# A change to a kernel

A Trainium2 kernel in Tile for eight cores. Each change is traced through the code before it is run; then its result is given, and at the end why.

## The inputs

From the reference program:

~~~python
kernel_name = 'mk_decoder_preln_d1_seqx_r8_3f6fa4'
~~~

The reference program's inputs, by name, type and shape, before any split over the cores:

~~~text
x: bfloat16 [16, 256, 128]
ctx_1024: bfloat16 [16, 64, 128]
L0_attn_Wq: bfloat16 [128, 128]
L0_attn_Wk: bfloat16 [128, 128]
L0_attn_Wv: bfloat16 [128, 128]
L0_attn_Wo: bfloat16 [128, 128]
L0_attn_gamma: bfloat16 [128]
L0_attn_beta: bfloat16 [128]
L0_xattn_Wk: bfloat16 [128, 128]
L0_xattn_Wv: bfloat16 [128, 128]
L0_xattn_bv: bfloat16 [128]
L0_xattn_Wq: bfloat16 [128, 128]
L0_xattn_bq: bfloat16 [128]
L0_xattn_Wo: bfloat16 [128, 128]
L0_xattn_bo: bfloat16 [128]
L0_ffn_Wr: bfloat16 [128, 8]
L0_ffn_br: bfloat16 [8]
L0_ffn_W1: bfloat16 [8, 128, 512]
L0_ffn_b1: bfloat16 [8, 512]
L0_ffn_W2: bfloat16 [8, 512, 128]
L0_ffn_b2: bfloat16 [8, 128]
~~~

## The kernel

This version passes the check below.

~~~python
import math
from contextlib import nullcontext
from concourse import mybir
from concourse.libnrt import PhysicalAddress, get_dma_mask_from_physical, logical_to_physical_core_id
from concourse.masks import make_identity
BF = mybir.dt.bfloat16
I32 = mybir.dt.int32
HIGH = 1e25
F32 = mybir.dt.float32
ALU = mybir.AluOpType
ACT = mybir.ActivationFunctionType
AX = mybir.AxisListType
_C8 = ("core_a", "core_b", "hbm")
def input_shard_spec():
    return {"x": (_C8, None, None), "ctx_1024": (_C8, None, None)}
def kernel(tc, ins, outs):
    nc = tc.nc
    out = outs[0]
    from contextlib import ExitStack
    with ExitStack() as es:
        const = es.enter_context(tc.sbuf_pool(name="const", bufs=1))
        work = es.enter_context(tc.sbuf_pool(name="work", bufs=2))
        hp = es.enter_context(tc.sbuf_pool(name="hp", bufs=6))
        psb = es.enter_context(tc.psum_pool(name="psb", bufs=2))
        psa = es.enter_context(tc.psum_pool(name="psa", bufs=2))
        psm = es.enter_context(tc.psum_pool(name="psm", bufs=1))
        alt = es.enter_context(tc.sbuf_pool(name="alt", bufs=2))
        chk = const.tile([128, 2, 34, 1], F32, name="chk")
        turn = [0]
        def mmb(b):
            def alloc(shape, dt=F32):
                return psm.tile(shape, dt, name="mm%d" % b, tag="mm%d" % b, bufs=1)
            return alloc
        def mm(shape, dt=F32):
            turn[0] ^= 1
            return mmb(turn[0])(shape, dt)
        def acc(shape, dt=F32):
            return psa.tile(shape, dt, name="acc", tag="acc")
        def vcopy(o, i):
            nc.vector.tensor_copy(o, i)
        def acopy(o, i):
            nc.scalar.copy(o, i)
        zt = const.tile([128, 128], BF, name="zt")
        nc.vector.memset(zt[:], 0.0)
        ident = const.tile([128, 128], BF, name="ident")
        make_identity(nc, ident[:])
        ones = const.tile([1, 128], BF, name="ones")
        nc.vector.memset(ones[:], 1.0)
        eps = const.tile([128, 1], F32, name="eps")
        nc.vector.memset(eps[:], 1e-5)
        vxs = [const.tile([128, 2, 16, 9], BF, name="vx%d" % b) for b in range(2)]
        vx1one = vxs[1][:, 0, :, 8]
        xn3 = const.tile([128, 4, 128], BF, name="xn3")
        for b in range(2):
            nc.vector.memset(vxs[b][:, :, :, 8:9], 1.0)
        nc.vector.memset(xn3[:, :, 0:1], 1.0)
        vo = const.tile([128, 2, 129], BF, name="vo")
        nc.gpsimd.memset(vo[:], 0.0)
        for b in range(2):
            nc.gpsimd.memset(vo[64 * b : 64 * b + 64, b, 128:129], 1.0)
        halves = [const.tile([128, 8, 256], BF, name="every%d" % g) for g in range(2)]
        for t in halves:
            nc.vector.memset(t[:], 0.0)
        everys = [halves[n // 2][64 * (n % 2) : 64 * (n % 2) + 64] for n in range(4)]
        flags = const.tile([1, 8, 16], BF, name="flags")
        with tc.block(schedule_with_timeline_sim=True):
            nc.scalar.preload_act_table_set("natural_log_exp_and_others")
            x_sb = const.tile([128, 4, 128], BF, name="x_sb")
            for g in range(2):
                nc.sync.dma_start(out=x_sb[:, 2 * g : 2 * g + 2, :], in_=ins["x"][:, 128 * g : 128 * g + 128, :].rearrange("b q d -> q b d"))
            xp = const.tile([128, 4, 128], BF, name="xp")
            wraw = {}
            def load_w(k, eng):
                wt = const.tile([128, 128], BF, name="raw_" + k)
                eng.dma_start(out=wt[:], in_=ins["L0_" + k][:, :])
                wraw[k] = wt
            load_w("attn_Wk", nc.scalar)
            load_w("attn_Wq", nc.sync)
            load_w("attn_Wv", nc.scalar)
            load_w("xattn_Wv", nc.scalar)
            ctx_sb = const.tile([128, 128], BF, name="ctx_sb")
            nc.sync.dma_start(out=ctx_sb[:], in_=ins["ctx_1024"].rearrange("b s d -> (b s) d"))
            load_w("xattn_Wk", nc.sync)
            load_w("xattn_Wq", nc.sync)
            load_w("attn_Wo", nc.sync)
            for g in range(2):
                for j in range(2):
                    nc.sync.dma_start(
                        out=xp[64 * j : 64 * j + 64, 2 * g : 2 * g + 2, :],
                        in_=ins["x"][:, 128 * g + j : 128 * g + 128 : 2, :].rearrange("b q d -> q b d"),
                    )
            load_w("xattn_Wo", nc.sync)
            def colvec(k):
                t = const.tile([128, 1], BF, name="c_" + k)
                nc.gpsimd.dma_start(out=t[:], in_=ins["L0_" + k].rearrange("(p o) -> p o", o=1))
                return t
            gam = colvec("attn_gamma")
            bet = colvec("attn_beta")
            bq = colvec("xattn_bq")
            bv = colvec("xattn_bv")
            bo = const.tile([1, 128], BF, name="bo")
            nc.gpsimd.dma_start(out=bo[:], in_=ins["L0_xattn_bo"].rearrange("(o p) -> o p", o=1))
            w1 = const.tile([128, 8, 512], BF, name="w1")
            w1r = const.tile([128, 8, 512], BF, name="w1r")
            w2 = const.tile([128, 8, 4, 128], BF, name="w2")
            wr = const.tile([128, 8], BF, name="wr")
            wrr = const.tile([128, 8], BF, name="wrr")
            b2 = const.tile([8, 128], BF, name="b2")
            nc.sync.dma_start(out=wr[:], in_=ins["L0_ffn_Wr"][:, :])
            nc.sync.dma_start(out=wrr[:], in_=ins["L0_ffn_Wr"][0:1, :].to_broadcast([128, 8]))
            nc.sync.dma_start(out=b2[:], in_=ins["L0_ffn_b2"][:, :])
            for h in range(2):
                s = slice(4 * h, 4 * h + 4)
                nc.sync.dma_start(out=w1[:, s, :], in_=ins["L0_ffn_W1"][s].rearrange("e d f -> d e f"))
                nc.sync.dma_start(
                    out=w1r[:, s, :], in_=ins["L0_ffn_W1"][s, 0:1].rearrange("e d f -> d e f").to_broadcast([128, 4, 512])
                )
                nc.sync.dma_start(out=w2[:, s, :, :], in_=ins["L0_ffn_W2"][s].rearrange("e (p k) d -> p e k d", k=4))
            hm = const.tile([128, 4], F32, name="hm")
            nc.vector.tensor_reduce(hm[:], ident[:].rearrange("p (g j w) -> p j g w", g=4, j=4), axis=AX.XY, op=ALU.add)
            kdiv = const.tile([128, 8], F32, name="kdiv")
            for k in range(8):
                nc.gpsimd.memset(kdiv[:, k : k + 1], 1.0 / (k + 1))
            mhalf = const.tile([128, 2], F32, name="mhalf")
            nc.gpsimd.memset(mhalf[:], -0.5)
            nc.gpsimd.tensor_tensor(mhalf[:], kdiv[:, 3:5], mhalf[:], op=ALU.pow)
            nc.gpsimd.memset(mhalf[:], -0.5)
            smask = const.tile([128, 32], F32, name="smask")
            nc.gpsimd.memset(smask[:], 1.0)
            nc.gpsimd.memset(smask[:, 0::8], 0.0)
            tri = const.tile([128, 128], BF, name="tri")
            nc.gpsimd.memset(tri[:], 1.0)
            nc.gpsimd.affine_select(
                out=tri[:], in_=tri[:], pattern=[[1, 2], [2, 64]], compare_op=ALU.is_ge, fill=0.0, base=0, channel_multiplier=-1
            )
            cmat = const.tile([128, 128], BF, name="cmat")
            nc.vector.tensor_scalar(cmat[:], ident[:], -1.0 / 128.0, None, op0=ALU.add)
            sel = const.tile([8, 4, 128], BF, name="sel")
            nc.vector.tensor_copy(sel[:], ident[0:8, 4:8].unsqueeze(2).to_broadcast([8, 4, 128]))
            betb = const.tile([128, 128], BF, name="betb")
            nc.gpsimd.tensor_copy(betb[:], bet[:].to_broadcast([128, 128]))
            def big2w(shape, dt):
                return psb.tile(shape, dt, name="big", tag="big")
            def transposed(src, pool=mm):
                p = pool([128, 128], BF)
                nc.tensor.transpose(p[:], src, ident[:])
                return p
            def wT(k, perm=False, ev=vcopy, pool=mm):
                p = transposed(wraw[k][:], pool)
                t = const.tile([128, 128], BF, name="T_" + k)
                if perm:
                    ev(t[:].rearrange("p (h d) -> p h d", h=16), p[:].rearrange("p (d h) -> p h d", h=16))
                else:
                    ev(t[:], p[:])
                return t
            def stats(src, name, pool):
                st = work.tile([128, 2, 6], F32, name="st_" + name)
                mv = work.tile([128, 2, 2], F32, name="mv_" + name)
                rs = work.tile([128, 2], F32, name="rs_" + name)
                for i in range(2):
                    nc.vector.bn_stats(st[:, i, :], src(i))
                    nc.vector.bn_aggr(mv[:, i, :], st[:, i, :])
                if not pool:
                    nc.scalar.activation(rs[:], mv[:, :, 1], ACT.Ln, bias=eps[:])
                    nc.scalar.activation(rs[:], rs[:], ACT.Exp, scale=-0.5)
                else:
                    ve = work.tile([128, 2], F32, name="ve_" + name)
                    vlast[name] = nc.vector.tensor_scalar(ve[:], mv[:, :, 1], 1e-5, None, op0=ALU.add)
                    nc.gpsimd.tensor_tensor(rs[:], ve[:], mhalf[:], op=ALU.pow)
                return mv, rs
            def apply_ln(dst, src, mv, rs, i):
                nc.vector.tensor_scalar(dst, src, mv[:, i, 0:1], rs[:, i : i + 1], op0=ALU.subtract, op1=ALU.mult)
            def to_T(srcs, name, mm, ev=vcopy):
                dst = work.tile([128, 256], BF, name="T_" + name)
                p = mm([128, 256], BF)
                for i in range(2):
                    plast["T"] = nc.tensor.transpose(p[:, i * 128 : (i + 1) * 128], srcs(i), ident[:])
                ev(dst[:], p[:])
                return dst
            W = {}
            roots, clamps, slast, plast = {}, {}, {}, {}
            kTs, qms, vlast = {}, {}, {}
            def ln1(b):
                xn1 = work.tile([128, 2, 128], BF, name="xn1")
                mv, rs = stats(lambda i: x_sb[:, 2 * b + i, :], "x1", False)
                for i in range(2):
                    apply_ln(xn1[:, i, :], x_sb[:, 2 * b + i, :], mv, rs, i)
                return to_T(lambda i: xn1[:, i, :], "x1", mm)
            def qkv_proj(g, xT):
                xq = xT[:].rearrange("p (b q j) -> p b j q", b=2, j=2)
                kT = work.tile([128, 2, 128], BF, name="kT")
                qm = work.tile([128, 4, 256], BF, name="qm")
                qb = work.tile([128, 256], BF, name="qb")
                pk = mm([128, 256])
                nc.tensor.matmul(pk[:], lhsT=W["kT"][:], rhs=xT[:], start=True, stop=True)
                pq = mm([128, 256])
                nc.tensor.matmul(pq[:], lhsT=W["qT"][:], rhs=xq, start=True, stop=True)
                vcopy(kT[:].rearrange("p b t -> p (b t)"), pk[:])
                if g == 0:
                    for j in range(2):
                        nc.scalar.activation(qm[:, j, :], pq[:], ACT.Copy, scale=hm[:, j : j + 1])
                qev = nc.vector.tensor_copy(qb[:], pq[:])
                for j in range(2 if g == 0 else 0, 4):
                    qev = nc.vector.tensor_scalar(qm[:, j, :], qb[:], hm[:, j : j + 1], None, op0=ALU.mult)
                pv = acc([128, 2, 128])
                for b in range(2):
                    nc.tensor.matmul(pv[:, b, :], lhsT=xT[:, b * 128 : (b + 1) * 128], rhs=W["vT"][:], start=True, stop=True)
                with tc.issue_after(qev.ins):
                    vlast[g] = nc.vector.tensor_copy(vxs[g][:, :, :, 0:8], pv[:].rearrange("p t (h d) -> p t h d", d=8))
                kTs[g], qms[g] = kT, qm
            def attn(g, hooks=(), safe=False):
                pv = acc([128, 2, 16, 9])
                hooks = list(hooks)
                scs = {}
                if g == 0:
                    steps = [
                        [[(4 * (2 * w + v) + j, b, 0) for b in range(2) for j in js] for v in range(2)]
                        for w, js in ((0, (0,)), (1, (0, 1)), (0, (1, 2)), (1, (2, 3)), (0, (3,)))
                    ]
                else:
                    steps = [
                        [[(4 * (2 * w + v) + j, b, s) for s in (1, 0) for j in (jj, jj + 1)] for v in range(2)]
                        for jj in (0, 2) for w in range(2) for b in range(2)
                    ]
                def scores(n):
                    sc = psb.tile([128, 2, 4, 128], F32, name="big", tag="big")
                    w = len(steps[n][0])
                    at = 0
                    while at < w:
                        h, b, s = steps[n][0][at]
                        m = 2 if at + 1 < w and steps[n][0][at + 1][1:] == (b, s) else 1
                        for u in range(2):
                            h = steps[n][u][at][0]
                            r = slice(32 * (h // 4), 32 * (h // 4) + 32)
                            slast[g] = nc.tensor.matmul(
                                sc[:, u, at : at + m, :], lhsT=kTs[s][r, b, :],
                                rhs=qms[g][r, h % 4 : h % 4 + m, b * 128 : (b + 1) * 128], start=True, stop=True,
                            )
                        at += m
                    scs[n] = sc
                def pv_of(n, pt):
                    for u in range(2):
                        for at, (h, b, s) in enumerate(steps[n][u]):
                            if s == g:
                                nc.tensor.matmul(pv[:, b, h, :], lhsT=pt[:, u, at, :], rhs=vxs[g][:, b, h, :], start=True, stop=(g == 0))
                                if g == 1:
                                    nc.tensor.matmul(pv[:, b, h, :], lhsT=pt[:, u, at + 2, :], rhs=vxs[0][:, b, h, :], start=False, stop=True)
                def probs(pt, n):
                    for u in range(2):
                        for at, (h, b, s) in enumerate(steps[n][u]):
                            if s != g:
                                continue
                            r = slice(32 * (h // 4), 32 * (h // 4) + 32)
                            p = mm([128, 2, 128])
                            for s2 in range(g + 1):
                                nc.tensor.matmul(
                                    p[:, s2, :], lhsT=qms[g][r, h % 4, b * 128 : (b + 1) * 128], rhs=kTs[s2][r, b, :], start=True, stop=True
                                )
                            z = alt.tile([128, 2, 128], F32, name="z")
                            if g == 1:
                                vcopy(z[:, 0, :], p[:, 0, :])
                            nc.vector.tensor_tensor(z[:, g, :], p[:, g, :], hide[:], op=ALU.add)
                            zf = z[:, 0 : g + 1, :].rearrange("p s t -> p (s t)")
                            top = alt.tile([128, 1], F32, name="top")
                            nc.vector.tensor_reduce(top[:], zf, axis=AX.X, op=ALU.max)
                            nc.vector.tensor_scalar(zf, zf, top[:], None, op0=ALU.subtract)
                            pr = alt.tile([128, 2, 128], BF, name="pr")
                            nc.scalar.activation(pr[:, 0 : g + 1, :], z[:, 0 : g + 1, :], ACT.Exp, scale=1.0 / math.sqrt(8.0))
                            for s2 in range(g + 1):
                                vcopy(pt[:, u, at + (2 if s2 < g else 0), :], transposed(pr[:, s2, :])[:])
                if not safe:
                    scores(0)
                    scores(1)
                for n in range(len(steps)):
                    pt = hp.tile([128, 2, 4, 128], BF, name="pt", tag="pt", bufs=8)
                    w = len(steps[n][0])
                    if safe:
                        probs(pt, n)
                        pv_of(n, pt)
                        continue
                    nc.scalar.activation(pt[:, :, 0:w], scs.pop(n)[:, :, 0:w], ACT.Exp, scale=1.0 / math.sqrt(8.0))
                    for u in range(2):
                        nd = w if g == 0 else 2
                        dg = pt[:, u, 0:nd]
                        if u == 1:
                            nc.vector.tensor_tensor(dg, dg, tri[:].unsqueeze(1).to_broadcast([128, nd, 128]), op=ALU.mult)
                        else:
                            nc.gpsimd.affine_select(
                                out=dg, in_=dg, pattern=[[0, nd], [1, 2], [2, 64]], compare_op=ALU.is_ge,
                                fill=0.0, base=0, channel_multiplier=-1,
                            )
                    if hooks:
                        hooks.pop(0)()
                    if n + 2 < len(steps):
                        scores(n + 2)
                    pv_of(n, pt)
                assert not hooks
                rsum = chk[:, g, 0:32, :].rearrange("p (i h) o -> p i h o", i=2)
                if safe:
                    rsum = alt.tile([128, 2, 16, 1], F32, name="rsum")[:]
                qkv = work.tile([128, 2, 128], BF, name="qkv")
                nc.vector.reciprocal(rsum, pv[:, :, :, 8:9])
                vlast["qkv"] = nc.vector.tensor_tensor(
                    qkv[:].rearrange("p i (h d) -> p i h d", d=8), pv[:, :, :, 0:8], rsum.to_broadcast([128, 2, 16, 8]), op=ALU.mult
                )
                return qkv
            sc2 = 1.0 / math.sqrt(128.0)
            def chain(b, qkv, safe=False, hook=None):
                mm = mmb(b)
                qT = to_T(lambda i: qkv[:, i, :], "q", mm, acopy if b == 1 else vcopy)
                mv, rs = stats(lambda i: qkv[:, i, :], "q", b == 0)
                plast["q", b] = plast["T"]
                if hook:
                    hook()
                x2 = work.tile([128, 2, 128], F32, name="x2")
                p = mm([128, 2, 128])
                for i in range(2):
                    plast["x2", b] = nc.tensor.matmul(p[:, i, :], lhsT=qT[:, i * 128 : (i + 1) * 128], rhs=W["wc"][:], start=True, stop=True)
                for i in range(2):
                    nc.vector.scalar_tensor_tensor(
                        x2[:, i, :], p[:, i, :], rs[:, i : i + 1], W["xb"][:, 2 * b + i, :], op0=ALU.mult, op1=ALU.add
                    )
                mv, rs = stats(lambda i: x2[:, i, :], "x2", pool=True)
                xn2 = work.tile([128, 2, 128], BF, name="xn2")
                for i in range(2):
                    apply_ln(xn2[:, i, :], x2[:, i, :], mv, rs, i)
                xn2T = to_T(lambda i: xn2[:, i, :], "x2", mm)
                px = work.tile([128, 128], BF, name="px")
                p = mm([128, 128])
                if safe:
                    for i in range(2):
                        r = slice(64 * i, 64 * i + 64)
                        nc.tensor.matmul(p[:, r], lhsT=xn2T[:, i * 128 : (i + 1) * 128], rhs=W["A"][:, r], start=True, stop=False)
                        nc.tensor.matmul(p[:, r], lhsT=bqb[:], rhs=kpT[:, r], start=False, stop=True)
                    z = alt.tile([128, 2, 64], F32, name="zx")
                    top = alt.tile([128, 2], F32, name="topx")
                    nc.vector.tensor_reduce(top[:], p[:].rearrange("p (b s) -> p b s", b=2), axis=AX.X, op=ALU.max)
                    for i in range(2):
                        nc.vector.tensor_scalar(z[:, i, :], p[:, 64 * i : 64 * i + 64], top[:, i : i + 1], None, op0=ALU.subtract)
                    pr = alt.tile([128, 128], BF, name="prx")
                    nc.scalar.activation(pr[:], z[:].rearrange("p b s -> p (b s)"), ACT.Exp, scale=sc2)
                    vcopy(px[:], transposed(pr[:], mm)[:])
                else:
                    for i in range(2):
                        r = slice(64 * i, 64 * i + 64)
                        nc.tensor.matmul(p[r, :], lhsT=W["A"][:, r], rhs=xn2T[:, i * 128 : (i + 1) * 128], start=True, stop=True)
                    nc.scalar.activation(px[:], p[:], ACT.Exp, scale=sc2, bias=W["cb"][:])
                x3 = work.tile([128, 2, 128], F32, name="x3")
                pv = mm([128, 2, 129])
                plast["pv", b] = nc.tensor.matmul(pv[:], lhsT=px[:], rhs=vo[:], start=True, stop=True)
                rx = alt.tile([128, 2, 1], F32, name="rx")[:] if safe else chk[:, b, 32:34, :]
                nc.vector.reciprocal(rx, pv[:, :, 128:129])
                for i in range(2):
                    nc.vector.scalar_tensor_tensor(x3[:, i, :], pv[:, i, 0:128], rx[:, i, :], x2[:, i, :], op0=ALU.mult, op1=ALU.add)
                mv, rs = stats(lambda i: x3[:, i, :], "x3", b == 1)
                for i in range(2):
                    apply_ln(xn3[:, 2 * b + i, 1:128], x3[:, i, 1:128], mv, rs, i)
                xn3T = to_T(lambda i: xn3[:, 2 * b + i, :], "x3", mm, acopy if b == 0 else vcopy)
                plast["x3", b] = plast["T"]
                return x3, xn3T
            def gates(b, xn3T):
                mm = mmb(b)
                pr = mm([128, 2, 8])
                for i in range(2):
                    nc.tensor.matmul(pr[:, i, :], lhsT=xn3T[:, i * 128 : (i + 1) * 128], rhs=wr[:], start=True, stop=True)
                sh = [128, 2, 8]
                v = nc.vector
                zs = work.tile(sh, F32, name="zs")
                for i in range(2):
                    v.max(zs[:, i, :], pr[:, i, :])
                cz = work.tile([128, 2, 2, 8], F32, name="cz")
                cs = work.tile([128, 2, 2, 8], F32, name="cs")
                zo = work.tile(sh, F32, name="zo")
                top = zs[:, :, 0:1].to_broadcast(sh)
                v.tensor_tensor(cz[:, 0], zs[:], top, op=ALU.subtract)
                v.tensor_tensor(cz[:, 1], cz[:, 0], cz[:, 0], op=ALU.mult)
                v.tensor_tensor(zo[:], pr[:], top, op=ALU.subtract)
                v.tensor_tensor_scan(
                    cs[:].rearrange("p q i k -> p (q i k)"), smask[:], cz[:].rearrange("p q i k -> p (q i k)"), 0.0, op0=ALU.mult, op1=ALU.add
                )
                kd = kdiv[:].rearrange("p (o k) -> p o k", o=1).to_broadcast(sh)
                mean = work.tile(sh, F32, name="mean")
                dk = work.tile(sh, F32, name="dk")
                dl = work.tile(sh, F32, name="dl")
                v.tensor_tensor(mean[:], cs[:, 0], kd, op=ALU.mult)
                v.scalar_tensor_tensor(dk[:], cs[:, 1], -4.0, kd, op0=ALU.add, op1=ALU.mult)
                v.tensor_tensor(dl[:], mean[:], mean[:], op=ALU.mult)
                v.tensor_tensor(dl[:], dl[:], dk[:], op=ALU.subtract)
                clamps[b] = v.tensor_scalar(dl[:], dl[:], 1e-18, None, op0=ALU.max)
                nc.scalar.activation(dl[:], dl[:], ACT.Ln)
                roots[b] = nc.scalar.activation(dl[:], dl[:], ACT.Exp, scale=0.5)
                off = work.tile(sh, F32, name="off")
                sup = work.tile(sh, F32, name="sup")
                ts = work.tile([128, 2, 1], F32, name="ts")
                v.tensor_tensor(off[:], mean[:], cz[:, 0], op=ALU.subtract)
                v.tensor_scalar(mean[:], mean[:], 4.0, None, op0=ALU.add)
                v.tensor_tensor(sup[:], dl[:], off[:], op=ALU.is_ge)
                v.tensor_tensor(mean[:], mean[:], dl[:], op=ALU.subtract)
                v.tensor_tensor(sup[:], sup[:], mean[:], op=ALU.mult)
                v.tensor_reduce(ts[:, :, 0], sup[:], axis=AX.X, op=ALU.max)
                v.scalar_tensor_tensor(zo[:], zo[:], 4.0, ts[:].to_broadcast(sh), op0=ALU.add, op1=ALU.subtract)
                for i in range(2):
                    v.scalar_tensor_tensor(zo[:, i], zo[:, i], 0.0, zo[:, i], op0=ALU.max, op1=ALU.mult, accum_out=ts[:, i])
                gb = work.tile(sh, BF, name="gb")
                g = gb if b == 0 else work.tile(sh, F32, name="g")
                v.scalar_tensor_tensor(sup[:], ts[:].to_broadcast(sh), 1e-9, zo[:], op0=ALU.mult, op1=ALU.is_lt)
                clamps["g"] = v.reciprocal(ts[:], ts[:])
                for i in range(2):
                    v.scalar_tensor_tensor(g[:, i], zo[:, i], ts[:, i], sup[:, i], op0=ALU.mult, op1=ALU.mult)
                if b == 1:
                    vcopy(gb[:], g[:])
                pg = mm([8, 256], BF)
                for i in range(2):
                    nc.tensor.transpose(pg[:, i * 128 : (i + 1) * 128], gb[:, i, :], ident[:])
                gT = work.tile([8, 256], BF, name="gT")
                vcopy(gT[:], pg[:])
                return g, gT
            def ffn0(x3, xn3T, g, gT, safe=False):
                ob = work.tile([128, 2, 128], BF, name="ob")
                hts, st = {}, {}
                def up(e):
                    ph = psb.tile([128, 4, 256], F32, name="big", tag="big")
                    for k in range(4):
                        nc.tensor.matmul(ph[:, k, :], lhsT=w1[:, e, k::4], rhs=xn3T[:], start=True, stop=True)
                    hts[e] = hp.tile([128, 4, 256], BF, name="ht", tag="ht", bufs=12)
                    with tc.issue_after(roots[0].ins) if e == 2 and not safe else nullcontext():
                        nc.scalar.activation(hts[e][:], ph[:], ACT.Relu)
                def gate(e):
                    yg = hp.tile([128, 2, 128], BF, name="yg", tag="yg", bufs=8)
                    with tc.issue_after(clamps[1].ins) if e >= 4 and not safe else nullcontext():
                        nc.vector.tensor_tensor(yg[:], st["y", e][:], g[:, :, e : e + 1].to_broadcast([128, 2, 128]), op=ALU.mult)
                    o = ob[:] if e == 7 else hp.tile([128, 2, 128], F32, name="sum", tag="sum", bufs=5)[:]
                    nc.gpsimd.tensor_tensor(o, yg[:], st["sum"], op=ALU.add)
                    st["sum"] = o
                def down(e):
                    ht = hts.pop(e)
                    if e % 2 == 0:
                        st["y"] = acc([128, 2, 2, 128])
                    yy = st["y", e] = st["y"][:, e % 2]
                    for i in range(2):
                        for k in range(4):
                            nc.tensor.matmul(
                                yy[:, i, :], lhsT=ht[:, k, i * 128 : (i + 1) * 128], rhs=w2[:, e, k, :], start=(k == 0), stop=(k == 3)
                            )
                up(0)
                up(1)
                yield ob
                for e in range(8):
                    if e + 2 < 8:
                        up(e + 2)
                    down(e)
                    if e == 1:
                        p = mmb(0)([128, 2, 128])
                        for i in range(2):
                            nc.tensor.matmul(p[:, i, :], lhsT=gT[:, i * 128 : (i + 1) * 128], rhs=b2[:], start=True, stop=True)
                        o = hp.tile([128, 2, 128], F32, name="sum", tag="sum", bufs=5)
                        nc.vector.tensor_tensor(o[:], p[:], x3[:], op=ALU.add)
                        st["sum"] = o[:]
                    if e % 2 == 1:
                        gate(e - 1)
                        gate(e)
                    yield ob
            def ffn1(x3, xn3T, g, gT, safe=False):
                obs = [work.tile([128, 128], BF, name="ob1%d" % i) for i in range(2)]
                hts = {}
                xg = work.tile([128, 4, 128], BF, name="xg")
                sums, odd, late = [x3[:, i, :] for i in range(2)], [None], [None]
                def total():
                    return hp.tile([128, 128], F32, name="sum1", tag="sum1", bufs=8)
                def up(n):
                    i, q = divmod(n, 4)
                    ph = psb.tile([128, 2, 4, 128], F32, name="big", tag="big")
                    for j in range(2):
                        for k in range(4):
                            nc.tensor.matmul(
                                ph[:, j, k, :], lhsT=w1[:, 2 * q + j, k::4], rhs=xg[:, 2 * q + j - 4, :] if n >= 6 else xn3T[:, i * 128 : (i + 1) * 128], start=True, stop=True
                            )
                    hts[n] = hp.tile([128, 2, 4, 128], BF, name="ht", tag="ht", bufs=12)
                    with tc.issue_after(roots[1].ins) if n == 1 and not safe else nullcontext():
                        nc.scalar.activation(hts[n][:], ph[:], ACT.Relu)
                def step(n):
                    i, q = divmod(n, 4)
                    ht = hts.pop(n)
                    ys = []
                    if n == 3:
                        p = mmb(1)([128, 4, 128])
                        for e in range(4):
                            nc.tensor.matmul(p[:, e, :], lhsT=sel[:, e, :], rhs=gT[:, 128:256], start=True, stop=True)
                        for e in (0, 2):
                            nc.vector.tensor_tensor(
                                xg[:, e : e + 2, :], p[:, e : e + 2, :], xn3T[:, 128:256].unsqueeze(1).to_broadcast([128, 2, 128]), op=ALU.mult
                            )
                    if n >= 6:
                        if n == 6:
                            late[0] = mmb(1)([128, 128])
                            nc.tensor.matmul(late[0][:], lhsT=gT[:, 128:256], rhs=b2[:], start=True, stop=False)
                        for j in range(2):
                            for k in range(4):
                                nc.tensor.matmul(
                                    late[0][:], lhsT=ht[:, j, k, :], rhs=w2[:, 2 * q + j, k, :], start=False, stop=(n == 7 and j + k == 4)
                                )
                        if n == 7:
                            nc.vector.tensor_tensor(obs[1][:], late[0][:], sums[1], op=ALU.add)
                        return
                    for j in range(2):
                        if j == 0:
                            y = (mmb(0) if n % 3 == 2 else acc)([128, 3, 128])
                            if n == 3:
                                nc.tensor.matmul(y[:, 2, :], lhsT=gT[:, 0:128], rhs=b2[:], start=True, stop=True)
                        for k in range(4):
                            nc.tensor.matmul(y[:, j, :], lhsT=ht[:, j, k, :], rhs=w2[:, 2 * q + j, k, :], start=(k == 0), stop=(k == 3))
                        ys.append(y[:, j, :])
                        if j == 1:
                            if n == 3:
                                o = total()
                                nc.vector.tensor_tensor(o[:], y[:, 2, :], odd[0], op=ALU.add)
                                odd[0] = o[:]
                            for y1 in ys:
                                e = 2 * q + j + 1 - len(ys)
                                o = obs[i] if e == 7 else total()
                                ys = ys[1:]
                                if i == 0 and e == 7:
                                    both = total()
                                    nc.vector.tensor_tensor(both[:], sums[0], odd[0], op=ALU.add)
                                    sums[0] = both[:]
                                chain = odd if i == 0 and e in (1, 3, 5) else sums
                                if chain is odd and e == 1:
                                    nc.vector.tensor_scalar(o[:], y1, g[:, i, e : e + 1], None, op0=ALU.mult)
                                else:
                                    nc.vector.scalar_tensor_tensor(o[:], y1, g[:, i, e : e + 1], chain[i], op0=ALU.mult, op1=ALU.add)
                                chain[i] = o[:]
                up(0)
                up(1)
                yield obs
                for n in range(8):
                    if n + 2 < 8:
                        up(n + 2)
                    step(n)
                    yield obs
            W["kT"] = wT("attn_Wk", ev=acopy)
            W["qT"] = wT("attn_Wq", ev=acopy)
            xT0 = ln1(0)
            W["vT"] = wT("attn_Wv", perm=True)
            qkv_proj(0, xT0)
            xT1 = ln1(1)
            wk2T = const.tile([128, 3, 128], BF, name="wk2T")
            p = psb.tile([128, 3, 128], BF, name="big", tag="big")
            for n, src in enumerate([ctx_sb, wraw["xattn_Wk"], wraw["xattn_Wv"]]):
                nc.tensor.transpose(p[:, n, :], src[:], ident[:])
            acopy(wk2T[:], p[:])
            ctxT, k2T, v2T = (wk2T[:, n, :] for n in range(3))
            woT_f = const.tile([128, 2, 128], BF, name="woT_f")
            woT = const.tile([128, 128], BF, name="woT")
            kpT = const.tile([128, 128], BF, name="kpT")
            vT2 = const.tile([128, 128], BF, name="vT2")
            o2T = woT_f[:, 1, :]
            def prep_kv():
                p = acc([128, 2, 128], BF)
                for n, src in enumerate([wraw["attn_Wo"], wraw["xattn_Wo"]]):
                    nc.tensor.transpose(p[:, n, :], src[:], ident[:])
                vcopy(woT_f[:], p[:])
                nc.vector.tensor_scalar(woT[:], woT_f[:, 0, :], gam[:], None, op0=ALU.mult)
                p = acc([128, 2, 128])
                nc.tensor.matmul(p[:, 0, :], lhsT=k2T, rhs=ctxT, start=True, stop=True)
                nc.tensor.matmul(p[:, 1, :], lhsT=v2T, rhs=ctxT, start=True, stop=True)
                vcopy(kpT[:], p[:, 0, :])
                nc.vector.tensor_scalar(vT2[:], p[:, 1, :], bv[:], None, op0=ALU.add)
            def prep_A():
                p = mmb(0)([128, 129])
                nc.tensor.matmul(p[:, 0:128], lhsT=wraw["xattn_Wq"][:], rhs=kpT[:], start=True, stop=True)
                nc.tensor.matmul(p[:, 128:129], lhsT=kpT[:], rhs=bq[:], start=True, stop=True)
                W["A"] = const.tile([128, 128], BF, name="A")
                vcopy(W["A"][:], p[:, 0:128])
                W["cb"] = const.tile([128, 1], F32, name="cb")
                nc.vector.tensor_scalar(W["cb"][:], p[:, 128:129], sc2, None, op0=ALU.mult)
            def prep_o():
                p = mm([128, 2, 128])
                nc.tensor.matmul(p[:, 0, :], lhsT=cmat[:], rhs=woT[:], start=True, stop=True)
                nc.tensor.matmul(p[:, 1, :], lhsT=betb[:], rhs=woT_f[:, 0, :], start=True, stop=True)
                W["wc"] = const.tile([128, 128], BF, name="wc")
                vcopy(W["wc"][:], p[:, 0, :])
                W["xb"] = const.tile([128, 4, 128], F32, name="xb")
                nc.vector.tensor_tensor(W["xb"][:], p[:, 1, :].unsqueeze(1).to_broadcast([128, 4, 128]), xp[:], op=ALU.add)
            def prep_vo():
                p = mmb(1)([128, 128])
                nc.tensor.matmul(p[:], lhsT=vT2[:], rhs=o2T, start=True, stop=False)
                nc.tensor.matmul(p[:], lhsT=ones[:], rhs=bo[:], start=False, stop=True)
                vlast["vo"] = p
            def fill_vo():
                with tc.issue_after(vlast["q"].ins):
                    for b in range(2):
                        r = slice(64 * b, 64 * b + 64)
                        nc.vector.tensor_copy(vo[r, b, 0:128], vlast["vo"][r, :])
            def fold_wr():
                with tc.issue_after(vlast[1].ins):
                    nc.vector.tensor_tensor(wr[:], wr[:], wrr[:], op=ALU.subtract)
                nc.sync.dma_start(out=wr[0:1], in_=ins["L0_ffn_br"].rearrange("(o p) -> o p", o=1))
            def fold_w1(h):
                s = slice(4 * h, 4 * h + 4)
                with tc.issue_after(ve0[h].ins):
                    for e in range(4 * h, 4 * h + 4):
                        nc.vector.tensor_tensor(w1[:, e, :], w1[:, e, :], w1r[:, e, :], op=ALU.subtract)
                nc.sync.dma_start(out=w1[0:1, s], in_=ins["L0_ffn_b1"][s].rearrange("(o e) f -> o e f", o=1))
            def behind(f):
                def run():
                    with tc.issue_after(slast[0].ins):
                        f()
                return run
            qkv0 = attn(0, [behind(lambda: qkv_proj(1, xT1)), behind(prep_kv), prep_o, lambda: (prep_A(), prep_vo())])
            fold_wr()
            x3_0, xn3T_0 = chain(0, qkv0, hook=fill_vo)
            ve0 = [vlast["q"], vlast["x2"]]
            gates0 = gates(0, xn3T_0)
            qkv1 = attn(1)
            fold_w1(0)
            fold_w1(1)
            x3_1, xn3T_1 = chain(1, qkv1)
            gates1 = gates(1, xn3T_1)
            idle = psb.tile([128, 128], F32, name="big", tag="big")
            for place, count in ((None, 8), (("pv", 0), 16), (("q", 1), 8), (("x2", 1), 8), (("x3", 0), 5)):
                with tc.issue_after(plast[place].ins) if place else nullcontext():
                    for _ in range(count):
                        nc.tensor.matmul(idle[:], lhsT=zt[:], rhs=zt[:], start=True, stop=True)
            steps0 = ffn0(x3_0, xn3T_0, *gates0)
            steps1 = ffn1(x3_1, xn3T_1, *gates1)
            for _ in range(7):
                next(steps0)
            next(steps1)
            for ob0 in steps0:
                pass
            fine = work.tile([128, 68], BF, name="fine")
            flat = chk[:].rearrange("p g n o -> p (g n o)")
            low = work.tile([128, 68], F32, name="low")
            nc.gpsimd.tensor_scalar(low[:], flat, HIGH, None, op0=ALU.is_lt)
            nc.gpsimd.tensor_scalar(fine[:], flat, 1.0 / HIGH, None, op0=ALU.is_gt)
            nc.gpsimd.tensor_tensor(fine[:], fine[:], low[:], op=ALU.mult)
            okp = work.tile([128, 1], BF, name="okp")
            nc.vector.tensor_reduce(okp[:], fine[:], axis=AX.X, op=ALU.min)
            p = mmb(0)([1, 16])
            nc.tensor.matmul(p[:], lhsT=okp[:], rhs=vx1one, start=True, stop=True)
            bad = work.tile([1, 16], BF, name="bad")
            nc.vector.tensor_scalar(bad[:], p[:], 127.5, None, op0=ALU.is_lt)
            for _ in range(3):
                next(steps1)
        whole = [[t[:] for t in halves] + [flags[:]], [list(range(8))]]
        def to_first(parts, cc):
            for arm in tc.SwitchCoreId([mybir.EngineType.Pool], n=256):
                rank = arm.logical % 8
                cores = [logical_to_physical_core_id(arm.logical - rank + r, arm.node_id_4, trn_type="TRN2") for r in range(8)]
                masks = [get_dma_mask_from_physical(c, cores[0]) for c in cores]
                first = PhysicalAddress.from_phys(cores[0])
                for n, ob in parts:
                    for j in range(2):
                        cc.remote_dma(
                            everys[n][:, rank, 128 * j : 128 * j + 128], ob[64 * j : 64 * j + 64], remote_sem=cc.sems[n],
                            dma_engine_mask=masks[rank], pid=first.pnc, routing_id=first.rid,
                        )
                if rank == 0:
                    for n, ob in parts:
                        cc.wait_inc(cc.sems[n], 2 * sum(m.bit_count() for m in masks), acquire=[everys[n]])
        def store(n):
            g, i = divmod(n, 2)
            nc.sync.dma_start(
                out=out[i::2, 128 * g : 128 * g + 128, :].rearrange("r (q j) d -> q r (j d)", j=2), in_=everys[n]
            )
        with tc.collective(replica_groups=whole[1], shared_outs=whole[0], sems=5) as cc:
            to_first([(i, ob0[:, i, :]) for i in range(2)], cc)
            cc.remote_dma_broadcast_einops(flags[:], bad[:], remote_sem=cc.sems[4], repeat="R p f -> S p R f")
            cc.wait_inc(cc.sems[4], 16, acquire=[flags[:]])
            with tc.block(schedule_with_timeline_sim=True):
                obs1 = next(steps1)
            to_first([(2, obs1[0])], cc)
            for i in range(3):
                store(i)
            with tc.block(schedule_with_timeline_sim=True):
                for obs1 in steps1:
                    pass
            flag = work.tile([1, 1], I32, name="flag")
            nc.vector.tensor_reduce(flag[:], flags[:, :, 0], axis=AX.X, op=ALU.max)
            unsafe = nc.values_load(flag[0:1, 0:1], min_val=0, max_val=1)
            to_first([(3, obs1[1])], cc)
            store(3)
        with tc.If(unsafe != 0, preferred_fallthrough_block=False):
            hide = const.tile([128, 128], F32, name="hide")
            nc.gpsimd.memset(hide[:], 0.0)
            for j in range(2):
                h = hide[64 * j : 64 * j + 64, :]
                nc.gpsimd.affine_select(out=h, in_=h, pattern=[[-1, 128]], compare_op=ALU.is_ge, fill=-1e30, base=j, channel_multiplier=2)
            bqb = const.tile([128, 128], BF, name="bqb")
            vcopy(bqb[:], bq[:].to_broadcast([128, 128]))
            work = alt
            res = []
            for g, ffn in ((0, ffn0), (1, ffn1)):
                x3, xn3T = chain(g, attn(g, safe=True), safe=True)
                for ob in ffn(x3, xn3T, *gates(g, xn3T), safe=True):
                    pass
                res.append(ob)
            with tc.collective(replica_groups=whole[1], shared_outs=whole[0], sems=4) as cc:
                for n in range(4):
                    for j in range(2):
                        ob = res[0][:, n, :] if n < 2 else res[1][n - 2][:]
                        cc.remote_dma_broadcast_einops(
                            everys[n][:, :, 128 * j : 128 * j + 128], ob[64 * j : 64 * j + 64],
                            remote_sem=cc.sems[n], repeat="R p f -> S p R f",
                        )
                for n in range(4):
                    cc.wait_inc(cc.sems[n], 32, acquire=[everys[n]])
                    store(n)
~~~

## The check

Each version is built for the chip and then run in the instruction-level simulator with its race detector on. The run must end, and the outputs must be finite and agree with the reference within bounds. A version can fail by a data race, a semaphore race, a deadlock, NaN or inf, wrong values, a read of memory that it has not written, or a refusal by the build. The simulator fills memory that was never written with NaN and refuses most reads of bytes that still belong to an earlier tile. Tile gives a tile its slot at its first write; tiles of one tag take their slots in the order in which the code first writes them, while other ready work may be reordered; a deadlock over slots is found when the kernel is built.

## Change 1, to the kernel above

~~~diff
--- before.py
+++ after.py
@@ -59,8 +59,6 @@
         for b in range(2):
             nc.gpsimd.memset(vo[64 * b : 64 * b + 64, b, 128:129], 1.0)
         halves = [const.tile([128, 8, 256], BF, name="every%d" % g) for g in range(2)]
-        for t in halves:
-            nc.vector.memset(t[:], 0.0)
         everys = [halves[n // 2][64 * (n % 2) : 64 * (n % 2) + 64] for n in range(4)]
         flags = const.tile([1, 8, 16], BF, name="flags")
         with tc.block(schedule_with_timeline_sim=True):
~~~

### Trace

1. The diff has one hunk. It drops `for t in halves: nc.vector.memset(t[:], 0.0)`. It touches the two const tiles `every0` and `every1`, each [128, 8, 256] BF, 4096 bytes per partition, and so the four views `everys[0..3]`, each 64 partitions of one half. No semaphore, pool tag, shape or index is altered; two VectorE instructions go.

2. What the memset covered: every byte of both halves, on all eight cores, since the code before the collectives is the same for each core. The question is who else writes those bytes before `store(n)` reads them.

3. The writers left are in `to_first`. Each arm runs `cc.remote_dma(everys[n][:, rank, 128 * j : 128 * j + 128], ..., pid=first.pnc, routing_id=first.rid)`, with `first = PhysicalAddress.from_phys(cores[0])`. The destination core is therefore always rank 0. For n=0, rank 0 writes slice [:, 0, 0:128] and [:, 0, 128:256] of rank 0's SBUF; rank 3 writes [:, 3, :] of rank 0's SBUF; rank 7 writes [:, 7, :] of rank 0's SBUF. Eight ranks times two j of 128 columns fill 8 x 256 over 64 partitions. The same holds for n=1, 2, 3.

4. Rank 0 is thus complete without the memset. `if rank == 0:` then `cc.wait_inc(cc.sems[n], 2 * sum(m.bit_count() for m in masks), acquire=[everys[n]])` counts both transfers of each of eight senders before the read. `store(n)` on rank 0 reads landed bytes. No gap on that core.

5. Ranks 1 to 7: no remote DMA names them as destination in `to_first`, and their arms hold no wait. The only other writer of `everys` is `cc.remote_dma_broadcast_einops(everys[n][...])` under `tc.If(unsafe != 0, ...)`. That stands later in the code than the first stores, and is taken only when a flag is raised.

6. Is `store` limited to rank 0? Its body is `nc.sync.dma_start(out=out[i::2, 128 * g : 128 * g + 128, :]..., in_=everys[n])`, called in `for i in range(3): store(i)` and again as `store(3)`. Both calls stand outside the `tc.SwitchCoreId` arms and outside `if rank == 0`. All eight cores issue all four stores. On rank 1, `store(0)` reads `halves[0][0:64]`, all 8 x 256 elements, and nothing has written one of them. `store(1)` reads partitions 64 to 127 of the same tile; `store(2)` and `store(3)` do the same for `halves[1]`.

7. Could another tile's data lie there? `halves` come from `const` with bufs=1 under the names `every0` and `every1`, each allocated once, so no earlier tile of the same tag exists. The bytes are unwritten, and the simulator fills those with NaN. The stores on ranks 1 to 7 then carry NaN into `out`. Before the change they carried zeros, which were finite though not the result.

8. Slot allocation: does a tile whose first write is remote get placed? `flags` is the parallel case in the printed code: a const tile with no memset, listed in `whole`, first written by a broadcast and read after `cc.wait_inc(..., acquire=[flags[:]])`. It differs in that its broadcast reaches every core. How the builder treats a first write inside a switch arm is not printed, so no refusal is claimed.

9. Ordering: the memset was also a local write before the remote writes, so removing it leaves one write fewer to order. The remote writes and the stores keep the same semaphores. The two dropped instructions ran on VectorE, next to `vo`'s GpSimd memsets, and shared no operand with neighbours. No race comes from this.

10. One doubt remains: whether the outputs of ranks 1 to 7 are looked at. Zeros there passed before, so their values are evidently not compared with the reference. The check asks for finite data, and NaN moved by a DMA into an output tensor is met on every schedule. The Trainium skill does not say how an unwritten read is reported.

11. Weighing: the certain fault is that seven cores store two tiles that nothing on them has written. It is at once an unwritten read and, through the NaN fill, NaN in an output. Since the fill makes the read show as NaN, the non-finite report is the likelier first symptom, with the unwritten-read report close behind. A pass is possible only if the other ranks' output is ignored altogether. The forecast is a failure by NaN.

Verdict before the run: it produces NaN or inf (chance of passing: 20 in 100).

### Result

The version read memory that it had not written, or went out of bounds.

~~~text
concourse.bass_interp.WorkerFailure: Worker process crashed during simulation: 3 (exit code 1), 5 (exit code 1)
Worker 3 raised RuntimeError: Attempt to read data for sbuf tensor every0_137 (id: 15) accessed memory that's uninitialized
(The other workers' errors are in this exception's `raised`, and on stderr.)
~~~

## Trying a fix

Step 6 found this fault: workers 3 and 5 are among the ranks whose `store` reads `every0` (`every0_137`) without a sender. Every core stores, so every core must receive; the broadcast of the `unsafe` branch in `to_first` supplies that, for `every1` too, without zeros.

~~~diff
--- before.py
+++ after.py
@@ -643,18 +643,12 @@
         whole = [[t[:] for t in halves] + [flags[:]], [list(range(8))]]
         def to_first(parts, cc):
-            for arm in tc.SwitchCoreId([mybir.EngineType.Pool], n=256):
-                rank = arm.logical % 8
-                cores = [logical_to_physical_core_id(arm.logical - rank + r, arm.node_id_4, trn_type="TRN2") for r in range(8)]
-                masks = [get_dma_mask_from_physical(c, cores[0]) for c in cores]
-                first = PhysicalAddress.from_phys(cores[0])
-                for n, ob in parts:
-                    for j in range(2):
-                        cc.remote_dma(
-                            everys[n][:, rank, 128 * j : 128 * j + 128], ob[64 * j : 64 * j + 64], remote_sem=cc.sems[n],
-                            dma_engine_mask=masks[rank], pid=first.pnc, routing_id=first.rid,
-                        )
-                if rank == 0:
-                    for n, ob in parts:
-                        cc.wait_inc(cc.sems[n], 2 * sum(m.bit_count() for m in masks), acquire=[everys[n]])
+            for n, ob in parts:
+                for j in range(2):
+                    cc.remote_dma_broadcast_einops(
+                        everys[n][:, :, 128 * j : 128 * j + 128], ob[64 * j : 64 * j + 64],
+                        remote_sem=cc.sems[n], repeat="R p f -> S p R f",
+                    )
+            for n, ob in parts:
+                cc.wait_inc(cc.sems[n], 32, acquire=[everys[n]])
         def store(n):
             g, i = divmod(n, 2)
~~~

Each receiver gains 2 from each of 8 senders for each of two `j`, so 32 per `cc.sems[n]`, and both column halves of all eight rank slots are filled before `store(n)`. The form is printed in the fallback branch. The risk is in running it here: sends interleaved with blocks, and whether a shared tile without a local write is ordered against the later collective. `flags` already works that way, so a pass is likely. Chance of passing: 80 in 100.

The patched version passed the check.

The pass confirms that the landed broadcasts can stand in for the zeros on all eight cores; it was not run on a chip. The patch cures the fault and keeps the memsets out. It gives up the single destination: each half now goes to eight cores, and their stores wait for 32. "every core must receive" is too strong: `store` could instead be limited to rank 0. "`flags` already works that way" is too strong as well: the later collective lists `flags` among its shared outputs but sends nothing into it, while it does send into `everys`.

## Why change 1 failed

The deciding rule is in the message and the stated check: a `dma_start`'s read of unwritten SBUF memory is itself a failure in the simulator, whatever becomes of the output. In the kernel that passed, the two `nc.vector.memset(t[:], 0.0)` protected these stores on the seven ranks that receive nothing: they read zeros.

On a chip (not run) rank 0 would be unaffected by this; ranks 1 to 7 would write leftover SBUF bytes to `out`. Whether anything uses those outputs is not printed.

The trace in hindsight. The cause was right, but the announced symptom was not: the run ended at the unwritten read, with no NaN output reported. Step 6 decided it, by seeing that all eight cores issue the stores.

Step 7, "then carry NaN into `out`", is false: the read of `every0` raised an error. Step 10, "NaN moved by a DMA into an output tensor is met on every schedule", is false for the same reason. Step 11, "the non-finite report is the likelier first symptom", is false: the unwritten-read report came first. Its "through the NaN fill, NaN in an output" and "A pass is possible only if the other ranks' output is ignored altogether" are false too: the read itself ends the run, whatever becomes of those outputs. The slip lay in step 10, which left the form of the report open although the check lists such a read as a failure.

The numbers of steps 1 and 3 hold: 4096 bytes, 8 x 256 over 64 partitions. Step 8's doubt about placement is settled: `every0` was placed. In the patched version ranks 1 to 7 still read these bytes, but only after the broadcasts have filled them.

To carry over. When a clearing memset is dropped from a gather buffer that only one core receives into, check on every core who writes each byte that anything later reads, a store included, and whether that read is limited to the receiving core.
